# A change to a kernel

A Trainium2 kernel in Tile. Each change is traced through the code before it is run; then its result is given, and at the end why.

## The inputs

From the reference program:

~~~python
kernel_name = 'mk_gnn_resnorm_d2_gnn_r8_6564ee'
_drawn_inputs = setup_inputs
def setup_inputs(seed: int=0):
    np.random.seed(seed)
    _w = jnp.asarray
    def _rec_inputs():
        import jax
        import jax.numpy as jnp
        _gk = jax.random.key(seed)
        x = -0.000202 + 1 * jax.random.normal(jax.random.fold_in(_gk, 1), (12500, 256), jnp.float32)
        src = jax.random.randint(jax.random.fold_in(_gk, 2), (200000,), 0, 12500, jnp.int32)
        dst = jax.random.randint(jax.random.fold_in(_gk, 3), (200000,), 0, 12500, jnp.int32)
        _o = jnp.argsort(dst, stable=True)
        src = src[_o]
        dst = dst[_o]
        return (x, src, dst)
    x, src, dst = _rec_inputs()
    def _L0_gnn_setup():
        import jax, jax.numpy as jnp
        import numpy as np
        N_NODES = 3125
        N_EDGES = 50000
        D = 256
        key = jax.random.key(seed)
        k1, k2, k3, k4, k5 = jax.random.split(key, 5)
        feat = jax.random.normal(k1, (N_NODES, D), dtype=jnp.float32)
        src = jax.random.randint(k2, (N_EDGES,), 0, N_NODES, dtype=jnp.int32)
        dst = jax.random.randint(k3, (N_EDGES,), 0, N_NODES, dtype=jnp.int32)
        a = float(np.sqrt(6.0 / (D + D)))
        W1 = jax.random.uniform(k4, (D, D), minval=-a, maxval=a, dtype=jnp.float32)
        W2 = jax.random.uniform(k5, (D, D), minval=-a, maxval=a, dtype=jnp.float32)
        b = jnp.zeros((D,), dtype=jnp.float32)
        return {'feat': feat, 'W1': W1, 'W2': W2, 'b': b, 'src': src, 'dst': dst}
    _L0_gnn_all = _L0_gnn_setup()
    _L0_gnn_in = {k: v for k, v in _L0_gnn_all.items() if k in ('W1', 'W2', 'b')}
    del _L0_gnn_all
    def _L1_gnn_setup():
        import jax, jax.numpy as jnp
        import numpy as np
        N_NODES = 12500
        N_EDGES = 200000
        IN_DIM = 256
        OUT_DIM = 256
        key = jax.random.key(seed)
        k1, k2, k3 = jax.random.split(key, 3)
        x = jax.random.normal(k1, (N_NODES, IN_DIM), dtype=jnp.float32)
        limit = 0.1 * np.sqrt(6.0 / (IN_DIM + OUT_DIM))
        W = jax.random.uniform(k2, (OUT_DIM, IN_DIM), dtype=jnp.float32, minval=-limit, maxval=limit)
        b = jnp.zeros((OUT_DIM,), dtype=jnp.float32)
        edge_index = jax.random.randint(k3, (2, N_EDGES), 0, N_NODES, dtype=jnp.int64)
        return {'x': x, 'W': W, 'b': b, 'edge_index': edge_index}
    _L1_gnn_all = _L1_gnn_setup()
    _L1_gnn_in = {k: v for k, v in _L1_gnn_all.items() if k in ('W', 'b')}
    del _L1_gnn_all
    return {'x': x, 'src': src, 'dst': dst, 'L0_gnn_W1': _L0_gnn_in['W1'], 'L0_gnn_W2': _L0_gnn_in['W2'], 'L0_gnn_b': _L0_gnn_in['b'], 'L1_gnn_W': _L1_gnn_in['W'], 'L1_gnn_b': _L1_gnn_in['b']}
def setup_inputs(seed=0):
    import zlib
    import numpy as np
    out = dict(_drawn_inputs(seed))
    spreads = {'L0_gnn_b': (0.0, 0.8), 'L1_gnn_b': (0.0, 0.1)}
    factors = {'L0_gnn_W2': 3.893}
    for name, (base, spread) in spreads.items():
        noise = np.random.default_rng([zlib.crc32(name.encode()), seed]).standard_normal(out[name].shape)
        drawn = base * np.exp(spread * noise) if base else spread * noise
        out[name] = jnp.asarray(drawn.astype(out[name].dtype))
    for name, factor in factors.items():
        out[name] = (out[name] * factor).astype(out[name].dtype)
    return out
~~~

## The kernel

This version passes the check below. Parts that the changes do not touch are left out, as marked.

~~~python
from contextlib import ExitStack
import numpy as np
import concourse.bass as bass
import concourse.tile as tile
from concourse import mybir
from concourse._compat import with_exitstack
F32 = mybir.dt.float32
F16 = mybir.dt.float16
I32 = mybir.dt.int32
ALU = mybir.AluOpType
AF = mybir.ActivationFunctionType
AX = mybir.AxisListType
PS = bass.MemoryType.PSUM
DR = bass.MemoryType.DRAM
N = 12500
E = 200000
D = 256
P = 128
NT = (N + P - 1) // P
NPAD = NT * P
NCH = (E + P - 1) // P
NQ = (NCH + P - 1) // P
LOSC = 2048.0
BIG = 3.6e9
ECH = 125
EIT = E // ECH
HC = 100
SB = 5
NSA = 22
SMP = 32
DBG = {}
PTAB = (1, 4)
VTAB = ()
SEG = 4
NPIECE = 8
NBUILD = 11
LEAD = 5
DV1 = 0.12
DV2 = 0.45
ZSIG = 5.0
NP1 = 56
NP2 = 48
KS = 68
GB = 4
GU = 2
LAU = 5
WGRP = 0.6
WBUILD = 0.35
WBUILD0 = 0.8
WEXP = 0.3
SH1 = 0.0
SH2 = 0.0
PB = 4
PC = 18
PCAP = PC * P
NG = 25
NS = 32 * NT
def rows_of(t):
    return min(P, N - t * P)
def seg_windows():
    nn = SEG * P
# ... lines 62 to 67 left out
    for k in range(KS):
        e0, e1 = k * P, (k + 1) * P - 1
        lo = int(np.searchsorted(up[1:], e0, side="right"))
        hi = int(np.searchsorted(dn[:nn], e1, side="right")) - 1
        lo = max(0, min(lo, nn - 1))
        hi = max(lo, min(hi, nn - 1))
        win.append((lo // 32, hi // 32))
    return win
WIN = seg_windows()
MW = 32 * max(b - a + 1 for a, b in WIN)
FIRST, LAST = {}, {}
# ... lines 79 to 108 left out
def gnn_kernel(ctx, tc, x, src, dst, W1, W2, b0, W, b1, c_16, c_32, c_sel, c_tri, out):
    nc = tc.nc
    V, A, T_, G_ = nc.vector, nc.scalar, nc.tensor, nc.gpsimd
    cp = ctx.enter_context(tc.tile_pool(name="const", bufs=1))
    dp = ctx.enter_context(tc.tile_pool(name="dram", bufs=1, space=DR))
    tab1 = dp.tile([N, 2 * D], F16, name="tab1")
    tab2 = dp.tile([N, 2 * D], F16, name="tab2")
    x1d = dp.tile([N, D], F32, name="x1d")
    k16 = cp.tile([P, sum(w for _, w in C16)], F16, name="k16")
    nc.sync.dma_start(k16, c_16)
    k32 = cp.tile([P, sum(w for _, w in C32)], F32, name="k32")
# ... lines 120 to 133 left out
    ones = cp.tile([P, 1], F32, name="ones")
    V.memset(ones, 1.0)
    ones16 = cp.tile([P, 1], F16, name="ones16")
    V.memset(ones16, 1.0)
    w1s = cp.tile([P, 2, D], F32, name="w1s")
    w2s = cp.tile([P, 2, D], F32, name="w2s")
    wts = cp.tile([P, 2, D], F32, name="wts")
    b0s = cp.tile([P, D], F32, name="b0s")
    b1s = cp.tile([P, D], F32, name="b1s")
    NSEG = NP1 // SEG
    NPE = NT - NP2
    NPBT = (NPE + PB - 1) // PB
    srcI = cp.tile([P, NSEG * KS], I32, name="srcI")
    drelP = cp.tile([P, NSEG * KS, 2], F16, name="drelP")
    dslP = cp.tile([P, NPE, NG, 2], F16, name="dslP")
    ovS = cp.tile([P, NPBT], I32, name="ovS")
    ovD = cp.tile([P, NPBT, 2], F16, name="ovD")
    ssl = dp.tile([NPE, NT, 32], F16, name="ssl")
    starts = cp.tile([1, NT + NSEG], I32, name="starts")
    r = cp.tile([P, NT], F32, name="r")
    r2k = cp.tile([P, NT], F32, name="r2k")
    rlo = cp.tile([P, NT], F32, name="rlo")
    mask = cp.tile([P, NT], F32, name="mask")
    deg = cp.tile([P, NT], F32, name="deg")
    V.memset(deg, 0.0)
    rdeg = cp.tile([P, NT], F32, name="rdeg")
    bfac = cp.tile([P, NT], F32, name="bfac")
    eps = cp.tile([P, 1], F32, name="eps")
    V.memset(eps, 1e-5)
    mxs = cp.tile([P, NT], F32, name="mxs")
    V.memset(mxs, 0.0)
    bad = cp.tile([1, 1], I32, name="bad")
    TG = 7
    Tt = [cp.tile([P, min(TG, NT - t0), 2 * D], F16, name=f"T{t0}") for t0 in range(0, NT, TG)]
    V.memset(Tt[-1][64:, (NT - 1) % TG], 0.0)
    def trow(b):
        return Tt[b // TG][:, b % TG]
    def pairs(ap, g, h):
        return ap[:, :, None, :].to_broadcast([P, g, h, 2])
    def iot(ap, g, h):
        return ap.rearrange("p (h t) -> p h t", t=2)[:, None].to_broadcast([P, g, h, 2])
    def halves(ap):
        return ap.rearrange("p c (h t) -> p c h t", t=2)
    def xrow(b):
        return Tt[b // TG][:, b % TG].bitcast(F32)
    def load_x(t0):
        xt = Tt[t0 // TG].bitcast(F32)
        g = min(TG, NT - t0)
        gf = g if t0 + g < NT else g - 1
        nc.scalar.dma_start(xt[:, :gf], x[t0 * P:(t0 + gf) * P].rearrange("(g p) d -> p g d", p=P))
        if gf < g:
            nc.scalar.dma_start(xt[:N - (NT - 1) * P, gf], x[(NT - 1) * P:N])
    xgroups = list(range(0, NT, TG))
    with tc.tile_pool(name="p0", bufs=2) as p0, \
            tc.tile_pool(name="oh", bufs=2) as ohp, \
            tc.tile_pool(name="selp", bufs=1) as selp, \
            tc.tile_pool(name="p0ps", bufs=2, space=PS) as pp, \
            tc.tile_pool(name="dfps", bufs=3, space=PS) as dfp, \
            tc.tile_pool(name="hps", bufs=1, space=PS) as hp:
        sel = selp.tile([P, ECH, HC], F16, name="sel")
        for c0 in range(0, ECH, 25):
            nc.scalar.dma_start(sel[:ECH + 1, c0:c0 + 25].rearrange("p c h -> p (c h)"), c_sel[:, c0 * HC:(c0 + 25) * HC])
        wl = selp.tile([P, 2, D], F32, name="wl")
        dall = selp.tile([P, EIT], I32, name="dall")
        def side_loads():
            nc.scalar.dma_start(w1s, W1.rearrange("(k p) n -> p k n", p=P))
            nc.scalar.dma_start(w2s, W2.rearrange("(k p) n -> p k n", p=P))
            nc.scalar.dma_start(b0s, b0[None, :].to_broadcast([P, D]))
            nc.scalar.dma_start(b1s, b1[None, :].to_broadcast([P, D]))
            nc.scalar.dma_start(wl, W.rearrange("(o p) i -> p o i", p=P))
            nc.scalar.dma_start(dall[:ECH], dst.rearrange("(p c) -> p c", p=ECH))
        def side_work():
            for ib in range(2):
                wps = pp.tile([P, D], F32, name="wps", tag="tp")
# ... lines 208 to 211 left out
            dsm = selp.tile([P, ns], I32, name="dsm")
            V.tensor_single_scalar(dsm[:ECH], dall[:ECH].rearrange("p (a b) -> p a b", b=SMP)[:, :, 0], 7,
                                   op=ALU.logical_shift_right)
            dsf = selp.tile([P, ns, 2], F16, name="dsf")
            V.tensor_copy(dsf[:ECH], dsm[:ECH, :, None].to_broadcast([ECH, ns, 2]))
            cmp = selp.tile([P, ns, NT], F16, name="cmp")
            V.tensor_tensor(out=halves(cmp)[:ECH], in0=pairs(dsf, ns, NT // 2)[:ECH], in1=iot(iota16[:, :NT], ns, NT // 2)[:ECH],
                            op=ALU.is_lt)
            cps = hp.tile([1, NT], F32, name="cps")
            for i in range(ns):
                T_.matmul(cps, ones16[:ECH], cmp[:ECH, i], start=(i == 0), stop=(i == ns - 1))
            sf = selp.tile([1, NT], F32, name="sf")
# ... lines 224 to 228 left out
        hist = hp.tile([P, NT], F32, name="hist")
        hth = hp.tile([P, HC], F32, name="hth")
# ... lines 231 to 233 left out
        for q in range(nq):
            nr = min(ECH, EIT - q * ECH)
            e0 = q * ECH * ECH
            sl = p0.tile([P, ECH], I32, name="sl", bufs=4)
            nc.sync.dma_start(sl[:nr], src[e0:e0 + nr * ECH].rearrange("(c e) -> c e", e=ECH))
            hiI = p0.tile([P, ECH], I32, name="hiI")
            loI = p0.tile([P, ECH], I32, name="loI")
            V.tensor_single_scalar(hiI[:nr], sl[:nr], 7, op=ALU.logical_shift_right)
            V.tensor_single_scalar(loI[:nr], sl[:nr], 127, op=ALU.bitwise_and)
            hi = p0.tile([P, ECH], F16, name="hi")
            lo = p0.tile([P, ECH], F16, name="lo")
# ... lines 245 to 249 left out
            tp = pp.tile([P, 2, P], F16, name="tp", tag="tp")
# ... lines 251 to 253 left out
            lP = p0.tile([P, ECH, 2], F16, name="lP")
            V.tensor_copy(lP[:ECH, :nr], tp[:ECH, 0, :nr, None].to_broadcast([ECH, nr, 2]))
            if nd:
                hP = p0.tile([P, ECH, 2], F16, name="hP")
                V.tensor_copy(hP[:ECH, :nd], tp[:ECH, 1, na * SB:nr, None].to_broadcast([ECH, nd, 2]))
                ohh = ohp.tile([P, ECH - NSA * SB, NT], F16, name="ohh")
# ... lines 260 to 263 left out
            def ahead(sb):
                ohl = ohp.tile([P, SB, P], F16, name="ohl", bufs=5)
# ... lines 266 to 269 left out
                if sb < na:
                    df = dfp.tile([P, SB * HC], F32, name="df")
                    T_.matmul(df[:ECH], hi[:ECH + 1], sel[:ECH + 1, sb * SB:(sb + 1) * SB].rearrange("p c h -> p (c h)"),
                              start=True, stop=True)
                    th = ohp.tile([P, SB, HC], F16, name="th", bufs=4)
# ... lines 275 to 292 left out
        hd = selp.tile([P, NT], F32, name="hd")
        hcp = selp.tile([P, HC], F32, name="hcp")
# ... lines 295 to 302 left out
    def transposes(pool, dstt, srcs, R):
        ps = pool.tile([P, len(srcs) * 2, P], F32, name="zTp", tag="zm")
        for j, s in enumerate(srcs):
            for h in range(2):
                T_.transpose(ps[:, 2 * j + h, :R], s[:R, h * P:(h + 1) * P], ident[:R, :R])
        A.copy(dstt[:, :, :R], ps[:, :, :R])
    def drain(gen):
        try:
            while True:
                next(gen)
        except StopIteration as s_:
            return s_.value
    def ln_stats(np_, z, R):
        st = np_.tile([P, 6], F32, name="st")
        V.bn_stats(st[:R], z[:R])
        mv = np_.tile([P, 2], F32, name="mv")
        V.bn_aggr(mv[:R], st[:R])
        rs = np_.tile([P, 1], F32, name="rs")
        A.activation(rs[:R], mv[:R, 1:2], AF.Sqrt, bias=eps[:R])
        V.reciprocal(rs[:R], rs[:R])
        return mv, rs
    def node1(np_, zps, ops, xt, rS, mk, R):
        z1 = np_.tile([P, D], F32, name="z1")
        V.tensor_tensor(out=z1[:R], in0=xt[:R], in1=rS[:R], op=ALU.add)
        z2 = np_.tile([P, D], F32, name="z2")
        V.tensor_tensor(out=z2[:R], in0=xt[:R], in1=rS[:R], op=ALU.mult)
        yield
        zT = np_.tile([P, 4, P], F32, name="zT", tag="zT")
        transposes(zps, zT, [z1, z2], R)
        yield
        ops_ = ops.tile([P, D], F32, name="mm", tag="zm")
# ... lines 334 to 337 left out
        e = np_.tile([P, D], F32, name="e", tag="e")
# ... lines 339 to 341 left out
        sq = np_.tile([P, D], F16, name="sqe", tag="sqe")
        ss = np_.tile([P, 1], F32, name="ss")
# ... lines 344 to 348 left out
        z = np_.tile([P, D], F32, name="z", tag="z")
# ... lines 350 to 352 left out
    def node2(np_, zps, ops, x1t, S2, rd, bf, R):
        zT = np_.tile([P, 2, P], F32, name="zT2", tag="zT")
        transposes(zps, zT, [S2], R)
        yield
        mm = ops.tile([P, D], F32, name="mm", tag="zm")
# ... lines 358 to 360 left out
        u = np_.tile([P, D], F32, name="u", tag="z1")
        V.scalar_tensor_tensor(u[:R], b1s[:R], bf, x1t[:R], op0=ALU.mult, op1=ALU.add)
        z = np_.tile([P, D], F32, name="zz", tag="z")
# ... lines 364 to 366 left out
        o = np_.tile([P, D], F32, name="o", tag="z2")
        V.tensor_scalar(o[:R], z[:R], mv[:R, 0:1], rs[:R], op0=ALU.subtract, op1=ALU.mult)
        return o
    with tc.tile_pool(name="gath", bufs=8) as gp, tc.tile_pool(name="mp", bufs=10) as mp, \
            tc.tile_pool(name="noda", bufs=1) as npa, tc.tile_pool(name="nodb", bufs=1) as npb, \
            tc.tile_pool(name="one", bufs=1) as o1, \
            tc.tile_pool(name="two", bufs=2) as o2, \
            tc.tile_pool(name="gsb", bufs=3) as gsb, \
            tc.tile_pool(name="sps", bufs=2, space=PS) as sp, \
            tc.tile_pool(name="spe", bufs=1, space=PS) as spe, \
            tc.tile_pool(name="gps", bufs=3, space=PS) as gps, \
            tc.tile_pool(name="zps", bufs=1, space=PS) as zps, \
            tc.tile_pool(name="tps", bufs=1, space=PS) as tps:
        xts = {}
        def nload(lay, np_, t):
            R = rows_of(t)
            xt = np_.tile([P, D], F32, name="xt", tag="xt", bufs=2)
            nc.sync.dma_start(xt[:R], (x if lay == 0 else x1d)[t * P:t * P + R])
            xts[t] = xt
        def fn1(np_, t, S):
            R = rows_of(t)
            c = slice(t, t + 1)
            xt = xts.pop(t)
            sq = np_.tile([P, D], F16, name="sqx", tag="sqe")
            A.activation(sq[:R], xt[:R], AF.Square, accum_out=mxs[:R, t:t + 1])
            V.tensor_scalar(mask[:R, c], deg[:R, c], 0.5, None, op0=ALU.is_gt)
            sl = np_.tile([P, D], F32, name="slo", tag="e")
            A.activation(sl[:R], S[:R, D:], AF.Copy, scale=rlo[:R, c])
            rS = np_.tile([P, D], F32, name="rS", tag="z")
# ... lines 396 to 399 left out
            x1t = np_.tile([P, D], F32, name="x1t", tag="z2")
            V.tensor_scalar(x1t[:R], z[:R], mv[:R, 0:1], rs[:R], op0=ALU.subtract, op1=ALU.mult)
            row = np_.tile([P, 2, D], F16, name="row2")
            A.copy(row[:R, 0], x1t[:R])
            d = np_.tile([P, D], F32, name="dif", tag="z1")
# ... lines 405 to 408 left out
        def fn2(np_, t, S):
            R = rows_of(t)
# ... lines 411 to 415 left out
            sl = np_.tile([P, D], F32, name="slo2", tag="e")
            A.activation(sl[:R], S[:R, D:], AF.Copy, scale=1.0 / LOSC)
            S2 = np_.tile([P, D], F32, name="S2", tag="z")
# ... lines 419 to 423 left out
        def start_reg(i, top):
            if not chain:
                return nc.sync.value_load(starts[0:1, i:i + 1], min_val=0, max_val=top)
            with tc.issue_after(chain[-1].ins):
                return nc.sync.value_load(starts[0:1, i:i + 1], min_val=0, max_val=top)
        gens = {}
        def step(t):
            g = gens.get(t)
            if g is not None and next(g, 0) == 0:
                gens.pop(t)
        def begin(t, g):
            gens[t] = g
            step(t)
        def seg_prep(s):
            rv = start_reg(NT + s, E - KS * P)
            sl = o1.tile([P, P], I32, name="ssl_")
            dl = o1.tile([P, P], I32, name="sdl_")
            nc.sync.dma_start(sl[:KS], src[bass.ds(rv, KS * P)].rearrange("(c e) -> c e", e=P))
            chain.append(nc.sync.dma_start(dl[:KS], dst[bass.ds(rv, KS * P)].rearrange("(c e) -> c e", e=P)))
            sf = o1.tile([P, P], F32, name="ssf")
            A.copy(sf[:KS], sl[:KS])
            df = o1.tile([P, P], F16, name="sdf")
            V.tensor_scalar(df[:KS], dl[:KS], base[:KS], float(s * SEG * P), op0=ALU.subtract, op1=ALU.subtract)
            ps = tps.tile([P, P], F32, name="pt", tag="pt")
            T_.transpose(ps[:, :KS], sf[:KS], ident[:KS, :KS])
            V.tensor_copy(srcI[:, s * KS:(s + 1) * KS], ps[:, :KS])
            pd = tps.tile([P, P], F16, name="pd", tag="pt")
            T_.transpose(pd[:, :KS], df[:KS], ident16[:KS, :KS])
            V.tensor_copy(drelP[:, s * KS:(s + 1) * KS], pd[:, :KS, None].to_broadcast([P, KS, 2]))
        def pool_stream(lay, nseg):
# ... lines 454 to 456 left out
            def masks(s, b):
                k0 = b * GB
                c0 = s * KS + k0
                wb = 32 * max(WIN[k][1] - WIN[k][0] + 1 for k in range(k0, k0 + GB))
                m = mp.tile([P, GB, MW], F16, name="M")
                V.tensor_tensor(out=halves(m[:, :, :wb]), in0=iot(iota16[:, :wb], GB, wb // 2),
                                in1=pairs(drelP[:, c0:c0 + GB], GB, wb // 2), op=ALU.is_equal)
                M[s, b] = m
            def front(s, u):
                c0 = s * KS + u * GU
                rt = gp.tile([P, GU, 2 * D], F16, name="rowt")
                Rw[s, u] = rt
                for i in range(GU):
                    G_.indirect_dma_start(out=rt[:, i], out_offset=None, in_=tab[:, :],
                                          in_offset=bass.IndirectOffsetOnAxis(ap=srcI[:, c0 + i:c0 + i + 1], axis=0),
                                          bounds_check=N - 1, oob_is_err=False)
            def degs(s, i):
                t = s * SEG + i
                dg = tps.tile([P, 1], F32, name="dg", tag="pt")
                for blk in range(4 * i, 4 * i + 4):
                    for k in range(FIRST[blk], LAST[blk] + 1):
                        o = 32 * (blk - WIN[k][0])
                        T_.matmul(dg[32 * (blk % 4):32 * (blk % 4) + 32], M[s, k // GB][:, k % GB, o:o + 32], ones16,
                                  start=(k == FIRST[blk]), stop=(k == LAST[blk]))
                V.tensor_copy(deg[:, t:t + 1], dg)
            def back(s, u):
                for i in range(GU):
                    k = u * GU + i
                    for blk in range(WIN[k][0], WIN[k][1] + 1):
                        t, j = s * SEG + blk // 4, blk % 4
                        if t not in S:
                            S[t] = sp.tile([P, 2 * D], F32, name="S")
                            nload(lay, npb, t)
                        o = 32 * (blk - WIN[k][0])
                        T_.matmul(S[t][32 * j:32 * j + 32], M[s, k // GB][:, k % GB, o:o + 32], Rw[s, u][:, i],
                                  start=(k == FIRST[blk]), stop=(k == LAST[blk]))
            NU = KS // GU
            units = [(s, u) for s in range(nseg) for u in range(NU)]
            tile_last = [max(LAST[4 * i + j] for j in range(4)) // GU for i in range(SEG)]
            for n in range(len(units) + LAU):
                if n < len(units):
                    s, u = units[n]
                    if lay == 0 and u == NU // 2 and s + 1 < nseg:
                        L.append((0, lambda s=s: seg_prep(s + 1)))
                    if u % (GB // GU) == 0:
                        L.append((0, lambda s=s, b=u * GU // GB: masks(s, b)))
                    L.append((1, lambda s=s, u=u: front(s, u)))
                    if lay == 0:
                        for i in range(SEG):
                            if tile_last[i] == u:
                                L.append((0, lambda s=s, i=i: degs(s, i)))
                if n >= LAU:
                    s, u = units[n - LAU]
                    L.append((0, lambda s=s, u=u: back(s, u)))
                    for i in range(SEG):
                        if tile_last[i] == u:
                            L.append((0, lambda t=s * SEG + i: begin(t, fn(npb, t, S.pop(t)))))
                            pend += [s * SEG + i] * NPIECE
                    if pend:
                        L.append((0, lambda t=pend.pop(0): step(t)))
            L.extend((0, lambda t=t: step(t)) for t in pend)
            return L
        def bsize(pb):
            return min(PB, NPE - pb * PB)
        prep = {}
        def pe_load(pb):
            n = bsize(pb)
            sI = o2.tile([P, PB, PC], I32, name="psI")
            dI = o2.tile([P, PB, PC], I32, name="pdI")
            if n < PB:
                V.memset(sI, 0)
                V.memset(dI, 0)
            for i in range(n):
                t = NP2 + pb * PB + i
                rv = start_reg(t, E - PCAP)
                nc.sync.dma_start(sI[:, i], src[bass.ds(rv, PCAP)].rearrange("(p c) -> p c", c=PC))
                chain.append(nc.sync.dma_start(dI[:, i], dst[bass.ds(rv, PCAP)].rearrange("(p c) -> p c", c=PC)))
            prep[pb] = dict(s=sI, d=dI)
        def pe_prep(pb):
            t0 = NP2 + pb * PB
            q = prep[pb]
            n = bsize(pb)
            dl = o1.tile([P, PB, PC], F32, name="pdl")
            V.scalar_tensor_tensor(dl, q["d"], float(t0 * P), off, op0=ALU.subtract, op1=ALU.subtract)
            v = o1.tile([P, PB, PC], F32, name="pv")
            V.tensor_scalar(v, dl, 0.0, None, op0=ALU.is_ge)
            V.scalar_tensor_tensor(v, dl, 128.0, v, op0=ALU.is_lt, op1=ALU.mult)
            if n < PB:
                V.memset(v[:, n:], 0.0)
            hI = o1.tile([P, PB, PC], I32, name="phI")
            V.tensor_single_scalar(hI, q["s"], 7, op=ALU.logical_shift_right)
            bP = o2.tile([P, PB, PC, 2], F16, name="pbP")
            V.scalar_tensor_tensor(bP, v[:, :, :, None].to_broadcast([P, PB, PC, 2]), -512.0,
                                   hI[:, :, :, None].to_broadcast([P, PB, PC, 2]), op0=ALU.mult, op1=ALU.add)
            b16 = o2.tile([P, PB, PC], F16, name="pb16")
            V.tensor_copy(b16, bP[:, :, :, 0])
            lI = o1.tile([P, PB, PC], I32, name="plI")
            V.tensor_single_scalar(lI, q["s"], 127, op=ALU.bitwise_and)
            lP = o2.tile([P, PB, PC, 2], F16, name="plP")
            V.tensor_scalar(lP, lI[:, :, :, None].to_broadcast([P, PB, PC, 2]), 1.0, None, op0=ALU.add)
            dP = o2.tile([P, PB, PC, 2], F16, name="pdP")
            V.tensor_scalar(dP, dl[:, :, :, None].to_broadcast([P, PB, PC, 2]), 1.0, None, op0=ALU.add)
            code = o2.tile([P, PB, PC], F32, name="pcode")
            V.scalar_tensor_tensor(code, q["s"], 1024.0, dl, op0=ALU.mult, op1=ALU.add)
            V.scalar_tensor_tensor(code, code, 1.0, off, op0=ALU.add, op1=ALU.add)
            V.tensor_tensor(out=code, in0=code, in1=v, op=ALU.mult)
            rk = o2.tile([P, PB, PC], F32, name="prk")
            if n < PB:
                V.memset(rk, 0.0)
            q.update(b=bP, b16=b16, l=lP, dp=dP, code=code, rk=rk)
        def pe_build(pb, i):
            q = prep[pb]
            oh = o1.tile([P, PC, NT], F16, name="pohb")
            V.tensor_tensor(out=halves(oh[:, :, :NT]), in0=iot(iotab, PC, NT // 2), in1=pairs(q["b"][:, i], PC, NT // 2),
                            op=ALU.is_equal)
            pf = tps.tile([P, NT], F32, name="pf", tag="pt")
            for c in range(PC):
                T_.matmul(pf, triu16, oh[:, c, :NT], start=(c == 0), stop=(c == PC - 1))
            rs = o1.tile([P, PC], F32, name="prs")
            jk = o1.tile([P, NT], F16, name="pjk")
            for c in range(PC):
                if c % 3 == 0:
                    yield
                V.scalar_tensor_tensor(jk, pf, 1.0, oh[:, c, :NT], op0=ALU.mult, op1=ALU.mult, accum_out=rs[:, c:c + 1])
            yield
            eq = o1.tile([P, PC, PC], F16, name="peq")
            V.tensor_tensor(out=halves(eq), in0=iot(q["b16"][:, i], PC, PC // 2), in1=pairs(q["b"][:, i], PC, PC // 2),
                            op=ALU.is_equal)
            V.tensor_tensor(out=eq, in0=eq, in1=low, op=ALU.mult)
            wr = o1.tile([P, PC], F32, name="pwr")
            V.tensor_reduce(wr, eq, axis=AX.X, op=ALU.add)
            V.tensor_tensor(out=q["rk"][:, i], in0=wr, in1=rs, op=ALU.add)
            yield
            n = pb * PB + i
            rP = o1.tile([P, PC, 2], F16, name="prP")
            V.tensor_copy(rP, q["rk"][:, i, :, None].to_broadcast([P, PC, 2]))
            ohr = o1.tile([P, PC, 32], F16, name="pohr")
            V.tensor_tensor(out=halves(ohr), in0=iot(iota16[:, :32], PC, 16), in1=pairs(rP, PC, 16), op=ALU.is_equal)
            rh = o1.tile([P, PC, 64], F16, name="prh")
            V.tensor_tensor(out=halves(rh[:, :, :32]), in0=halves(ohr), in1=pairs(q["l"][:, i], PC, 16), op=ALU.mult)
            V.tensor_tensor(out=halves(rh[:, :, 32:]), in0=halves(ohr), in1=pairs(q["dp"][:, i], PC, 16), op=ALU.mult)
            yield
            sd = tps.tile([P, 64], F32, name="sd", tag="pt")
            for c in range(PC):
                T_.matmul(sd[:NT], oh[:, c, :NT], rh[:, c], start=(c == 0), stop=(c == PC - 1))
            s16 = o2.tile([P, 64], F16, name="ps16")
            A.copy(s16[:NT], sd[:NT])
            nc.sync.dma_start(ssl[n], s16[:NT, :32])
            yield
            dd = tps.tile([P, NG], F32, name="dd", tag="pt")
            for j in range(4):
                T_.matmul(dd[32 * j:32 * j + 32], s16[:NT, 32:], ej[:NT, j], start=True, stop=True)
            A.copy(dslP[:, n], dd[:, :, None].to_broadcast([P, NG, 2]))
        def pe_ovf(pb):
            q = prep[pb]
            sc = o1.tile([P, PB, PC], F32, name="psc")
            V.scalar_tensor_tensor(sc, q["rk"], 31.5, q["code"], op0=ALU.is_gt, op1=ALU.mult)
            m8 = o1.tile([P, 8], F32, name="pm8")
            V.max(out=m8, in_=sc.rearrange("p a b -> p (a b)"))
            pr = o1.tile([P, 8], F32, name="ppr")
            cn = o1.tile([P, 1], F32, name="pcn")
            c16 = o1.tile([P, 1], F16, name="pc16")
            V.tensor_scalar(pr, m8, 0.5, None, op0=ALU.is_gt)
            V.tensor_reduce(cn, pr, axis=AX.X, op=ALU.add)
            po = tps.tile([P, 1], F32, name="po", tag="pt")
            V.tensor_copy(c16, cn)
            T_.matmul(po, triu16, c16, start=True, stop=True)
            sb = o1.tile([P, 1], F32, name="psb")
            V.tensor_copy(sb, po)
            KO = 4
            pc = tps.tile([P, 1], F32, name="pc", tag="pt")
            for k in range(KO):
                oo = o1.tile([P, P], F32, name="poo")
                V.tensor_scalar(oo, iota16[:, :P], sb, float(k), op0=ALU.subtract, op1=ALU.is_equal)
                T_.matmul(pc, oo, m8[:, k:k + 1], start=(k == 0), stop=(k == KO - 1))
            ci = o1.tile([P, 1], I32, name="pci")
            V.tensor_scalar(ci, pc, 1.0, None, op0=ALU.subtract)
            cm = o1.tile([P, 1], I32, name="pcm")
            V.tensor_scalar(cm, pc, 1.0, 0.0, op0=ALU.subtract, op1=ALU.max)
            V.tensor_single_scalar(ovS[:, pb:pb + 1], cm, 10, op=ALU.logical_shift_right)
            V.tensor_single_scalar(cm, ci, 1023, op=ALU.bitwise_and)
            V.tensor_copy(ovD[:, pb], cm.to_broadcast([P, 2]))
            prep.pop(pb)
        ov = {}
        def ov_gather(lay, pb):
            g = o1.tile([P, 2 * D], F16, name="ovg")
            G_.indirect_dma_start(out=g, out_offset=None, in_=(tab1 if lay == 0 else tab2)[:, :],
                                  in_offset=bass.IndirectOffsetOnAxis(ap=ovS[:, pb:pb + 1], axis=0),
                                  bounds_check=N - 1, oob_is_err=False)
            m = o1.tile([P, 1, PB * P], F16, name="ovm")
            V.tensor_tensor(out=halves(m), in0=iot(iota16, 1, PB * P // 2), in1=pairs(ovD[:, pb:pb + 1], 1, PB * P // 2),
                            op=ALU.is_equal)
            ov[pb] = (g, m)
        ex = {}
        HG = ((0, 13), (13, NG))
        def expand(n, h):
            g0, g1 = HG[h]
            s0, s1 = P * g0, min(P * g1, NS)
            bc = o2.tile([P, 13 * P], F16, name="bc", bufs=3)
            nc.sync.dma_start(bc[:, :s1 - s0], ssl[n].rearrange("b r -> (b r)")[s0:s1][None, :].to_broadcast([P, s1 - s0]))
            V.tensor_scalar(bc[:, :s1 - s0], bc[:, :s1 - s0], pid1, None, op0=ALU.is_equal)
            od = o2.tile([P, 13, P], F16, name="od", bufs=2)
            V.tensor_tensor(out=halves(od[:, :g1 - g0]), in0=iot(iota1, g1 - g0, 64),
                            in1=pairs(dslP[:, n, g0:g1], g1 - g0, 64), op=ALU.is_equal)
            ex[n, h] = (bc, od)
        dgp = {}
        def pe_deg(n, h):
            pb, i = divmod(n, PB)
            t = NP2 + n
            bc, od = ex[n, h]
            g0, g1 = HG[h]
            if h == 0:
                dgp[n] = tps.tile([P, 2], F32, name="dg2", tag="pt")
            for g in range(g0, g1):
                K = min(P, (NT - 4 * g) * 32)
                T_.matmul(dgp[n][:, h:h + 1], od[:K, g - g0], ones16[:K], start=(g == g0), stop=(g == g1 - 1 and h == 0))
            if h == 1:
                T_.matmul(dgp[n][:, 1:2], ov[pb][1][:, 0, i * P:(i + 1) * P], ones16, start=False, stop=True)
                V.tensor_reduce(deg[:, t:t + 1], dgp.pop(n), axis=AX.X, op=ALU.add)
        cur = {}
        def group(lay, n, g, ei):
            h = int(g >= HG[1][0])
            bc, od = ex[n, h]
            g0 = HG[h][0]
            K = min(P, (NT - 4 * g) * 32)
            gp_ = gps.tile([P, 2 * D], F32, name="Gp")
            for j in range(4):
                b = 4 * g + j
                if b < NT:
                    T_.matmul(gp_[32 * j:32 * j + 32], bc[:, 32 * b - P * g0:32 * b - P * g0 + 32], trow(b), start=True, stop=True)
            gs = gsb.tile([P, 2 * D], F16, name="Gs")
            if ei:
                V.tensor_copy(gs[:K], gp_[:K])
            else:
                A.copy(gs[:K], gp_[:K])
            if g == 0:
                cur[n] = spe.tile([P, 2 * D], F32, name="Spe")
                nload(lay, npa, NP2 + n)
            T_.matmul(cur[n], od[:K, g - g0], gs[:K], start=(g == 0), stop=False)
        def finish(lay, n):
            pb, i = divmod(n, PB)
            g, m = ov[pb]
            S = cur.pop(n)
            T_.matmul(S, m[:, 0, i * P:(i + 1) * P], g, start=False, stop=True)
            begin(NP2 + n, (fn1 if lay == 0 else fn2)(npa, NP2 + n, S))
        builds = {}
        def bstep(n):
            g = builds.get(n)
            if g is None:
                g = builds[n] = pe_build(*divmod(n, PB))
            next(g, None)
        def pe_stream(lay, order, build, dvf):
            todo = []
            for n in order:
                f = []
                if n in build:
                    pb, i = divmod(n, PB)
                    if i == 0:
                        f += [(1, lambda pb=pb: pe_load(pb)), (1, lambda pb=pb: pe_prep(pb))]
                    f += [(WBUILD0 if n < order[0] + PB and lay == 0 else WBUILD, lambda n=n: bstep(n))] * NBUILD
                    if i == bsize(pb) - 1:
                        f.append((1, lambda pb=pb: pe_ovf(pb)))
                todo.append(f)
            first = min((k for k, f in enumerate(todo) if f), default=len(order))
            slot = [[] for _ in range(len(order) + 1)]
            for k, f in enumerate(todo):
                at = k - LEAD
                if first == 0 and k < PB:
                    at = -1 if k < 2 else 0
                slot[max(at + 1, 0 if k < 2 else 1)] += f
            def front(k):
                if k >= len(order):
                    return []
                n = order[k]
                pb, i = divmod(n, PB)
                f = [(0, lambda pb=pb: ov_gather(lay, pb))] if i == 0 and k else []
                for h in range(2):
                    f.append((WEXP, lambda n=n, h=h: expand(n, h)))
                return f
            def late(k):
                if lay or k >= len(order):
                    return []
                return [(0.4, lambda n=order[k], h=h: pe_deg(n, h)) for h in range(2)]
            pro = slot[0] + front(0)
            L = []
            for k, n in enumerate(order):
                gr = [(WGRP, lambda n=n, g=g: group(lay, n, g, int((g + 1) * dvf) > int(g * dvf))) for g in range(NG)]
                nd = [(0, lambda t=NP2 + order[k - 1]: step(t))] * NPIECE if k else []
                parts = [gr, front(k + 1), slot[k + 1], nd]
                L += merge(parts)
                if k == 0:
                    L += [(0, lambda pb=n // PB: ov_gather(lay, pb))]
                L += late(k) + [(0, lambda n=n: finish(lay, n))]
            L += [(0, lambda t=NP2 + order[-1]: step(t))] * NPIECE
            return pro, L
        def wmerge(sa, sb, shift):
            ta, tb = sum(w for w, _ in sa), sum(w for w, _ in sb)
            out_, i, j, pa, pb = [], 0, 0, 0.0, 0.0
            while i < len(sa) or j < len(sb):
                if j >= len(sb) or (i < len(sa) and pa / ta <= shift + pb / tb):
                    out_.append(sa[i][1])
                    pa += sa[i][0]
                    i += 1
                else:
                    out_.append(sb[j][1])
                    pb += sb[j][0]
                    j += 1
            return out_
        def merge(streams):
            out_, pos = [], [0] * len(streams)
            tot = sum(map(len, streams))
            for _ in range(tot):
                c = min((k for k in range(len(streams)) if pos[k] < len(streams[k])),
                        key=lambda k: (pos[k] + 0.5) / len(streams[k]))
                out_.append(streams[c][pos[c]])
                pos[c] += 1
            return out_
        def flags():
            fl = o1.tile([P, NT], F32, name="fl")
            V.tensor_scalar(fl, mxs, BIG, None, op0=ALU.is_lt)
            fs = o1.tile([P, 2], F32, name="fs")
# ... lines 778 to 783 left out
            fp = tps.tile([1, 2], F32, name="fp", tag="pt")
            T_.matmul(fp, ones, fs, start=True, stop=True)
            f2 = o1.tile([1, 2], F32, name="f2")
            V.tensor_scalar(f2[:, 0:1], fp[:, 0:1], P * NT - 0.5, None, op0=ALU.is_lt)
            V.tensor_scalar(f2[:, 1:2], fp[:, 1:2], float(E), None, op0=ALU.not_equal)
            V.tensor_tensor(out=bad, in0=f2[:, 0:1], in1=f2[:, 1:2], op=ALU.max)
        n1 = NP1 - NP2
        def table(t):
            R = rows_of(t)
            row = trow(t)
            y2 = gp.tile([P, GU, 2 * D], F16, name="rowt")[:, 0].bitcast(F32)
            if t % 7 in PTAB:
                G_.tensor_scalar(y2[:R], xrow(t)[:R], r2k[:R, t:t + 1], None, op0=ALU.mult)
            elif t % 7 in VTAB:
                V.tensor_scalar(y2[:R], xrow(t)[:R], r2k[:R, t:t + 1], None, op0=ALU.mult)
            else:
                A.activation(y2[:R], xrow(t)[:R], AF.Copy, scale=r2k[:R, t:t + 1])
            A.activation(row[:R, :D], y2[:R], AF.Copy, scale=1.0 / LOSC)
            V.scalar_tensor_tensor(row[:R, D:], row[:R, :D], -LOSC, y2[:R], op0=ALU.mult, op1=ALU.add)
            if t % TG == TG - 1 or t == NT - 1:
                ti = t // TG
                t0 = ti * TG
                g = t - t0 + 1 - int(R < P)
                nc.sync.dma_start(tab1[t0 * P:(t0 + g) * P].rearrange("(g p) d -> p g d", p=P), Tt[ti][:, :g])
                if R < P:
                    nc.sync.dma_start(tab1[t * P:t * P + R], row[:R])
        pro, rest = pe_stream(0, list(range(n1, NPE)), set(range(n1, NPE)), DV1)
        for f in merge([[lambda t=t: table(t) for t in range(NT)], [lambda: seg_prep(0)] + [f for _, f in pro]]):
            f()
        for f in wmerge(rest, pool_stream(0, NP1 // SEG), SH1):
            f()
        flags()
        for ti, t0 in enumerate(range(0, NT, TG)):
            g = min(TG, NT - t0)
            gf = g if t0 + g < NT else g - 1
            nc.sync.dma_start(Tt[ti][:, :gf], tab2[t0 * P:(t0 + gf) * P].rearrange("(g p) d -> p g d", p=P))
            if gf < g:
                nc.sync.dma_start(Tt[ti][:N - (NT - 1) * P, gf], tab2[(NT - 1) * P:N])
# ... lines 822 to 825 left out
def general_path(tc, nc, dp, cp, bad, x, src, dst, r, ident, c_tri, b0s, b1s, node1, node2, drain, out):
    C = D + 1
    ytab = dp.tile([N, C], F32, name="ytab")
    acc = dp.tile([N, C], F32, name="acc")
    rd = dp.tile([N, 1], F32, name="rd")
    flag = nc.values_load(bad[0:1, 0:1], min_val=0, max_val=1)
    NF = NT - 1
    with tc.If(flag > 0):
        with tc.tile_pool(name="f", bufs=1) as f, tc.tile_pool(name="fz", bufs=1, space=PS) as fz, \
                tc.tile_pool(name="fo", bufs=1, space=PS) as fo, tc.tile_pool(name="fq", bufs=1, space=PS) as fq:
            tri = f.tile([P, P], F32, name="tri")
            nc.sync.dma_start(tri, c_tri)
            for t in range(NT):
                R = rows_of(t)
                nc.sync.dma_start(rd[t * P:t * P + R], r[:R, t:t + 1])
            def each_tile(fn):
                with tc.For_i(0, NF * P, P) as o:
                    fn(o, P)
                fn(NF * P, N - NF * P)
            def sl(ap, o, R):
                return ap[bass.ds(o, R)] if not isinstance(o, int) else ap[o:o + R]
            def prep(o, R):
                xt = f.tile([P, D], F32, name="fx")
                nc.sync.dma_start(xt[:R], sl(x, o, R))
                rc = f.tile([P, 1], F32, name="frc")
                nc.sync.dma_start(rc[:R], sl(rd, o, R))
                y = f.tile([P, C], F32, name="fy")
                nc.vector.memset(y, 1.0)
                nc.vector.tensor_scalar(y[:R, :D], xt[:R], rc[:R], None, op0=ALU.mult)
                nc.sync.dma_start(sl(ytab, o, R), y[:R])
                clear(o, R)
            def clear(o, R):
                zr = f.tile([P, C], F32, name="fzr")
                nc.vector.memset(zr, 0.0)
                nc.sync.dma_start(sl(acc, o, R), zr[:R])
            def edges():
                with tc.For_i(0, E, ECH) as o:
                    si = f.tile([P, 1], I32, name="fsi")
                    di = f.tile([P, 1], I32, name="fdi")
                    nc.sync.dma_start(si[:ECH], src[bass.ds(o, ECH)].rearrange("(p o) -> p o", o=1))
                    nc.sync.dma_start(di[:ECH], dst[bass.ds(o, ECH)].rearrange("(p o) -> p o", o=1))
                    df = f.tile([P, 1], F32, name="fdf")
                    nc.vector.tensor_copy(df[:ECH], di[:ECH])
                    db = f.tile([P, P], F32, name="fdb")
                    nc.vector.tensor_copy(db[:ECH, :ECH], df[:ECH].to_broadcast([ECH, ECH]))
                    dT = fq.tile([P, P], F32, name="fdT")
                    nc.tensor.transpose(dT[:ECH, :ECH], db[:ECH, :ECH], ident[:ECH, :ECH])
                    A = f.tile([P, P], F32, name="fA")
                    nc.vector.tensor_scalar(A[:ECH, :ECH], dT[:ECH, :ECH], df[:ECH], None, op0=ALU.is_equal)
                    B = f.tile([P, P], F32, name="fB")
                    nc.vector.tensor_tensor(out=B[:ECH, :ECH], in0=A[:ECH, :ECH], in1=tri[:ECH, :ECH], op=ALU.mult)
                    cb = f.tile([P, 1], F32, name="fcb")
                    nc.vector.tensor_reduce(cb[:ECH], B[:ECH, :ECH], axis=AX.X, op=ALU.add)
                    wf = f.tile([P, 1], F32, name="fwf")
                    nc.vector.scalar_tensor_tensor(wf[:ECH], cb[:ECH], 65536.0, df[:ECH], op0=ALU.mult, op1=ALU.add)
                    wi = f.tile([P, 1], I32, name="fwi")
                    nc.vector.tensor_copy(wi[:ECH], wf[:ECH])
                    G = f.tile([P, C], F32, name="fG")
# ... lines 884 to 887 left out
                    cur = f.tile([P, C], F32, name="fcur")
# ... lines 889 to 892 left out
                    tot = fq.tile([P, C], F32, name="ftot")
                    nc.tensor.matmul(tot[:ECH], A[:ECH, :ECH], G[:ECH], start=True, stop=True)
                    nw = f.tile([P, C], F32, name="fnw")
# ... lines 896 to 899 left out
            def fin1(o, R):
                xt = f.tile([P, D], F32, name="fx")
                nc.sync.dma_start(xt[:R], sl(x, o, R))
                rc = f.tile([P, 1], F32, name="frc")
                nc.sync.dma_start(rc[:R], sl(rd, o, R))
                S = f.tile([P, C], F32, name="fS")
                nc.sync.dma_start(S[:R], sl(acc, o, R))
                mk = f.tile([P, 1], F32, name="fmk")
                nc.vector.tensor_scalar(mk[:R], S[:R, D:], 0.5, None, op0=ALU.is_gt)
                rS = f.tile([P, D], F32, name="frS")
                nc.vector.tensor_scalar(rS[:R], S[:R, :D], rc[:R], None, op0=ALU.mult)
                z, mv, rs = drain(node1(f, fz, fo, xt, rS, mk[:R], R))
                y = f.tile([P, C], F32, name="fy")
# ... lines 913 to 915 left out
            def fin2(o, R):
                xt = f.tile([P, C], F32, name="fx2")
                nc.sync.dma_start(xt[:R], sl(ytab, o, R))
                S = f.tile([P, C], F32, name="fS")
                nc.sync.dma_start(S[:R], sl(acc, o, R))
                g1 = f.tile([P, 1], F32, name="fg1")
                nc.vector.tensor_scalar(g1[:R], S[:R, D:], 1.0, None, op0=ALU.add)
                nc.vector.reciprocal(g1[:R], g1[:R])
                g2 = f.tile([P, 1], F32, name="fg2")
                nc.vector.tensor_tensor(out=g2[:R], in0=g1[:R], in1=S[:R, D:], op=ALU.mult)
                o_ = drain(node2(f, fz, fo, xt[:, :D], S, g1[:R], g2[:R], R))
                nc.sync.dma_start(sl(out, o, R), o_[:R])
# ... lines 928 to 933 left out
_INS = ["x", "src", "dst", "L0_gnn_W1", "L0_gnn_W2", "L0_gnn_b", "L1_gnn_W", "L1_gnn_b"]
_OUTS = [((N, D), "float32")]
def kernel(**inputs):
# ... lines 937 to 946 left out
    for name, a in arrays.items():
        args.append(nc.dram_tensor(name, a.shape, _mybir.dt.from_np(a.dtype), kind="ExternalInput").ap())
    for i, (shape, dtype) in enumerate(_OUTS):
        dt = _mybir.dt.from_np(np.dtype(dtype))
        args.append(nc.dram_tensor(f"out_{i}_dram", shape, dt, kind="ExternalOutput").ap())
# ... lines 952 to 957 left out
~~~

## The check

Each version is built for the chip and then run in the instruction-level simulator with its race detector on. The run must end, and the outputs must be finite and agree with the reference within bounds. A version can fail by a data race, a semaphore race, a deadlock, NaN or inf, wrong values, a read of memory that it has not written, or a refusal by the build. The simulator fills memory that was never written with NaN and refuses most reads of bytes that still belong to an earlier tile. Tile gives a tile its slot at its first write; tiles of one tag take their slots in the order in which the code first writes them, while other ready work may be reordered; a deadlock over slots is found when the kernel is built.

## Change 1, to the kernel above

~~~diff
--- before.py
+++ after.py
@@ -142,7 +142,16 @@
     b1s = cp.tile([P, D], F32, name="b1s")
     NSEG = NP1 // SEG
     NPE = NT - NP2
-    NPBT = (NPE + PB - 1) // PB
+    n1 = NP1 - NP2
+    batches = []
+    for lo_, hi_, head in ((0, n1, PB), (n1, NPE, 2)):
+        n = lo_
+        while n < hi_:
+            w = min(head if n == lo_ else PB, hi_ - n)
+            batches.append((n, w))
+            n += w
+    NPBT = len(batches)
+    where = {n0 + i: (pb, i) for pb, (n0, w) in enumerate(batches) for i in range(w)}
     srcI = cp.tile([P, NSEG * KS], I32, name="srcI")
     drelP = cp.tile([P, NSEG * KS, 2], F16, name="drelP")
     dslP = cp.tile([P, NPE, NG, 2], F16, name="dslP")
@@ -517,7 +526,7 @@
             L.extend((0, lambda t=t: step(t)) for t in pend)
             return L
         def bsize(pb):
-            return min(PB, NPE - pb * PB)
+            return batches[pb][1]
         prep = {}
         def pe_load(pb):
             n = bsize(pb)
@@ -527,13 +536,13 @@
                 V.memset(sI, 0)
                 V.memset(dI, 0)
             for i in range(n):
-                t = NP2 + pb * PB + i
+                t = NP2 + batches[pb][0] + i
                 rv = start_reg(t, E - PCAP)
                 nc.sync.dma_start(sI[:, i], src[bass.ds(rv, PCAP)].rearrange("(p c) -> p c", c=PC))
                 chain.append(nc.sync.dma_start(dI[:, i], dst[bass.ds(rv, PCAP)].rearrange("(p c) -> p c", c=PC)))
             prep[pb] = dict(s=sI, d=dI)
         def pe_prep(pb):
-            t0 = NP2 + pb * PB
+            t0 = NP2 + batches[pb][0]
             q = prep[pb]
             n = bsize(pb)
             dl = o1.tile([P, PB, PC], F32, name="pdl")
@@ -587,7 +596,7 @@
             V.tensor_reduce(wr, eq, axis=AX.X, op=ALU.add)
             V.tensor_tensor(out=q["rk"][:, i], in0=wr, in1=rs, op=ALU.add)
             yield
-            n = pb * PB + i
+            n = batches[pb][0] + i
             rP = o1.tile([P, PC, 2], F16, name="prP")
             V.tensor_copy(rP, q["rk"][:, i, :, None].to_broadcast([P, PC, 2]))
             ohr = o1.tile([P, PC, 32], F16, name="pohr")
@@ -661,7 +670,7 @@
             ex[n, h] = (bc, od)
         dgp = {}
         def pe_deg(n, h):
-            pb, i = divmod(n, PB)
+            pb, i = where[n]
             t = NP2 + n
             bc, od = ex[n, h]
             g0, g1 = HG[h]
@@ -694,7 +703,7 @@
                 nload(lay, npa, NP2 + n)
             T_.matmul(cur[n], od[:K, g - g0], gs[:K], start=(g == 0), stop=False)
         def finish(lay, n):
-            pb, i = divmod(n, PB)
+            pb, i = where[n]
             g, m = ov[pb]
             S = cur.pop(n)
             T_.matmul(S, m[:, 0, i * P:(i + 1) * P], g, start=False, stop=True)
@@ -703,17 +712,17 @@
         def bstep(n):
             g = builds.get(n)
             if g is None:
-                g = builds[n] = pe_build(*divmod(n, PB))
+                g = builds[n] = pe_build(*where[n])
             next(g, None)
         def pe_stream(lay, order, build, dvf):
             todo = []
             for n in order:
                 f = []
                 if n in build:
-                    pb, i = divmod(n, PB)
+                    pb, i = where[n]
                     if i == 0:
                         f += [(1, lambda pb=pb: pe_load(pb)), (1, lambda pb=pb: pe_prep(pb))]
-                    f += [(WBUILD0 if n < order[0] + PB and lay == 0 else WBUILD, lambda n=n: bstep(n))] * NBUILD
+                    f += [(WBUILD0 if n < order[0] + 8 and lay == 0 else WBUILD, lambda n=n: bstep(n))] * NBUILD
                     if i == bsize(pb) - 1:
                         f.append((1, lambda pb=pb: pe_ovf(pb)))
                 todo.append(f)
@@ -721,14 +730,14 @@
             slot = [[] for _ in range(len(order) + 1)]
             for k, f in enumerate(todo):
                 at = k - LEAD
-                if first == 0 and k < PB:
-                    at = -1 if k < 2 else 0
-                slot[max(at + 1, 0 if k < 2 else 1)] += f
+                if first == 0 and k < 8:
+                    at = k // 2 - 1
+                slot[at + 1] += f
             def front(k):
                 if k >= len(order):
                     return []
                 n = order[k]
-                pb, i = divmod(n, PB)
+                pb, i = where[n]
                 f = [(0, lambda pb=pb: ov_gather(lay, pb))] if i == 0 and k else []
                 for h in range(2):
                     f.append((WEXP, lambda n=n, h=h: expand(n, h)))
@@ -742,10 +751,10 @@
             for k, n in enumerate(order):
                 gr = [(WGRP, lambda n=n, g=g: group(lay, n, g, int((g + 1) * dvf) > int(g * dvf))) for g in range(NG)]
                 nd = [(0, lambda t=NP2 + order[k - 1]: step(t))] * NPIECE if k else []
+                if k == 0:
+                    L.append((0, lambda pb=where[n][0]: ov_gather(lay, pb)))
                 parts = [gr, front(k + 1), slot[k + 1], nd]
                 L += merge(parts)
-                if k == 0:
-                    L += [(0, lambda pb=n // PB: ov_gather(lay, pb))]
                 L += late(k) + [(0, lambda n=n: finish(lay, n))]
             L += [(0, lambda t=NP2 + order[-1]: step(t))] * NPIECE
             return pro, L
@@ -787,7 +796,6 @@
             V.tensor_scalar(f2[:, 0:1], fp[:, 0:1], P * NT - 0.5, None, op0=ALU.is_lt)
             V.tensor_scalar(f2[:, 1:2], fp[:, 1:2], float(E), None, op0=ALU.not_equal)
             V.tensor_tensor(out=bad, in0=f2[:, 0:1], in1=f2[:, 1:2], op=ALU.max)
-        n1 = NP1 - NP2
         def table(t):
             R = rows_of(t)
             row = trow(t)
~~~

### Trace

1. The hunks in order.
- `batches`, `NPBT`, `where`: NT = 98, NPE = 50, n1 = 8. Batches are (0,4), (4,4), (8,2), (10,4), (14,4) … (46,4), since 40 tiles after the head make ten batches. NPBT = 13, the same as the old (50+3)//4, so `ovS` and `ovD` keep their shapes.
- `bsize` returns `batches[pb][1]`; in `pe_load`, `pe_prep`, `pe_build` the base tile comes from `batches[pb][0]`. This touches `starts`, `psI`, `pdI`, `pv`, `prk` and the index into `ssl` and `dslP`.
- `pe_deg`, `finish`, `bstep`, `todo`, `front`: `where[n]` replaces `divmod`. This touches `ov[pb]` and the `ovm` column block.
- WBUILD0 covers the first 8 tiles; a merge weight only.
- `slot`: `at = k // 2 - 1` for the first 8 tiles when `first == 0`, and the `max(...)` clamp is gone.
- The first `ov_gather` moves ahead of the merge for k = 0. It reads `ovS`, `ovD` and `tab1`, and writes `ovg`, `ovm` (pool `o1`, one slot each).
- `n1` moves up; the value is the same.

2. Does `where` cover every tile with the right base? where[8] = (2,0), where[9] = (2,1), where[10] = (3,0), where[29] = (7,3), where[49] = (12,3). Batch 3 has t0 = 48+10 = 58, and `pe_load` reads `starts` for tiles 58..61. `dl` subtracts `t0 * P` and `off`, which depends only on the position in the batch. `pe_build` writes `ssl[n]` and `dslP[:, n]` at n = 10+i, and `expand(n, h)` reads the same n. `finish` takes `m[:, 0, i * P:(i + 1) * P]` with i ≤ 3, inside 512 columns.

3. The short batch is now pb = 2, the first user of the `o2` and `o1` slots. Are its unused columns written? `if n < PB: V.memset(sI, 0)` and the same for `dI` fill them. `V.memset(v[:, n:], 0.0)` zeroes the validity, so `code` is 0 there. `V.memset(rk, 0.0)` fills `rk` before `pe_ovf` reads all four columns. No unwritten byte reaches `sc`.

4. Slots for layer 0, with order = 8..49, k = n−8 and first = 0. k = 0,1 go to slot[0], k = 2,3 to slot[1], k = 4,5 to slot[2], k = 6,7 to slot[3]. From k = 8 on, at = k−5, so k = 8 goes to slot[4] and k = 41 to slot[37]. No index is negative. slot[0] runs in `pro`; slot[j] runs in iteration j−1. Batch 2 (k 0,1) is complete in `pro`, `pe_ovf(2)` included. Batch 3 (k 2..5) builds in iterations 0 and 1. Batch 4 (k 6..9) builds in iterations 2, 2, 3, 4. After that, tile k builds in iteration k−5.

5. Does `expand` read `ssl[n]` before it is written? `front(k+1)` runs in iteration k. Tiles k = 0,1 are built in `pro`, and `pro = slot[0] + front(0)` puts the expand after the builds. k = 2,3 are built in iteration 0 and expanded in iterations 1 and 2. k = 4,5 are built in iteration 1 and expanded in 3 and 4. k = 6,7 are built in 2 and expanded in 5 and 6. `pe_build` yields 6 + 4 = 10 times, so NBUILD = 11 steps reach the final `A.copy(dslP[:, n], ...)`. Every build is traced a full iteration before its expand.

6. The moved first gather: is `ovS[:, 2]` written? `pe_ovf(2)` is the last entry of todo[1], in `pro`, and `pro` is traced in full before `wmerge(rest, ...)`. The `tab1` stores come from `table(t)`, in the same earlier merge. The read follows its writers in trace order, and Tile records the dependency from tile access history.

7. Later gathers against `pe_ovf`. Batch 3: `pe_ovf(3)` ends slot[2], in iteration 1. `ov_gather(3)` is the first entry of `front(2)`, because where[10] has i = 0 and k = 2. `front(2)` also runs in iteration 1. Both are streams of one merge, `parts = [gr, front(k + 1), slot[k + 1], nd]`. Which comes first? `merge` picks the least `(pos + 0.5) / len`. `front(2)` has 3 entries, so the gather has key 0.5/3 = 0.167. slot[2] has 11 + 11 + 1 = 23 entries, so `pe_ovf(3)` has key 22.5/23 = 0.978. The gather is traced first. `wmerge` keeps the order inside `rest`. In the old schedule the second batch (k 4..7) had its `pe_ovf` in slot[3], iteration 2, and its gather in `front(4)`, iteration 3, one iteration later. That margin is gone.

8. What does the early gather read? `in_offset=bass.IndirectOffsetOnAxis(ap=ovS[:, pb:pb + 1], axis=0)` reads column 3 of `ovS`, and `pairs(ovD[:, pb:pb + 1], ...)` reads column 3 of `ovD`. The only printed writers are `V.tensor_single_scalar(ovS[:, pb:pb + 1], cm, 10, ...)` and `V.tensor_copy(ovD[:, pb], ...)` in `pe_ovf`. Neither tile has a memset at its allocation. At that point only column 2 is written. The later write in `pe_ovf(3)` is ordered after the read, as write after read. `oob_is_err=False` concerns the index value, and does not give the bytes a writer. This is a read of never-written SBUF on every schedule.

9. Could a slot cycle stop the build first? `ovg` and `ovm` have one slot. The gather for batch 3 is traced in iteration 1, before `late(1)` and `finish(9)`, which read batch 2's `ovg` and `ovm`. The new `ovm` write on VectorE waits for that release. The release needs `group(9, ·)`, `pe_deg(9)` and `finish(9)`. Those need `expand(9)`, traced in iteration 0, and the `Gs` copies, which use another tag. `pe_deg(9)` takes tag `pt` after the builds of k = 4,5 and `pe_ovf(3)`. The write in `pe_ovf(3)` to `ovS[:, 3]` waits for the gather's read of it, and the gather waits for the `ovg` slot, so for `finish(9)`. Is that a cycle? `pc` (tag `pt`) is released after `ci` and `cm` read it, ahead of the `ovS` write, so `dg2` gets its bank. A `pt` user in `seg_prep` or `degs` does not depend on `ovS`. The next `pcm` tile belongs to `pe_ovf(4)` in iteration 4, after `finish(9)`. The chain does not close.

10. The other batches. `pe_ovf(4)` is in iteration 4 and its gather in `front(6)`, iteration 5. For batch 5, k = 13 gives iteration 8 and the gather is in iteration 9. For batch 12, k = 41 gives iteration 36 and the gather is in iteration 37. Each has one iteration of margin. The two-slot `o2` tiles of batch 4 (iteration 2) reuse batch 2's slots, released in `pro`.

11. The layer 1 call to `pe_stream` lies in lines 822 to 825, which are left out. Without the clamp a negative `at + 1` would need a build at k < 4 with first > 0; the printed lines do not settle that, and it comes after layer 0.

12. One fault is certain: `ov_gather(0, 3)` reads `ovS[:, 3]` and `ovD[:, 3]` before `pe_ovf(3)` writes them, in iteration 1 of layer 0. Its later effect is lost overflow edges for tiles 58..61 in layer 0, or NaN in the mask input, but the read itself comes first. A slot deadlock was traced and does not close. The forecast is a failure by a read of unwritten memory, with wrong values as the fallback if that read is not flagged.

Verdict before the run: it reads memory that it has not written, or goes out of bounds (chance of passing: 5 in 100).

### Result

The version read memory that it had not written, or went out of bounds.

~~~text
RuntimeError: Attempt to read data for sbuf tensor ovS_79 (id: 18) accessed memory that's uninitialized
~~~

## Trying a fix

Step 8 found this fault, with step 7's merge keys: the message's `ovS_79` is `ovS`, whose column 3 `ov_gather(0, 3)` reads before `pe_ovf(3)` writes it. The cure emits each gather at its own iteration, once the overflow search is traced; `ovD` is covered too.

~~~diff
--- before.py
+++ after.py
@@ -738,6 +738,5 @@
                     return []
                 n = order[k]
-                pb, i = where[n]
-                f = [(0, lambda pb=pb: ov_gather(lay, pb))] if i == 0 and k else []
+                f = []
                 for h in range(2):
                     f.append((WEXP, lambda n=n, h=h: expand(n, h)))
@@ -752,8 +751,12 @@
                 gr = [(WGRP, lambda n=n, g=g: group(lay, n, g, int((g + 1) * dvf) > int(g * dvf))) for g in range(NG)]
                 nd = [(0, lambda t=NP2 + order[k - 1]: step(t))] * NPIECE if k else []
-                if k == 0:
-                    L.append((0, lambda pb=where[n][0]: ov_gather(lay, pb)))
+                fetch = [(0, lambda pb=where[n][0]: ov_gather(lay, pb))] if k == 0 or where[n][1] == 0 else []
+                hold = k == 0 and n in build and bsize(where[n][0]) > 2
+                if not hold:
+                    L += fetch
                 parts = [gr, front(k + 1), slot[k + 1], nd]
                 L += merge(parts)
+                if hold:
+                    L += fetch
                 L += late(k) + [(0, lambda n=n: finish(lay, n))]
             L += [(0, lambda t=NP2 + order[-1]: step(t))] * NPIECE
~~~

Batch 3 is now gathered at the start of iteration 2, after `pe_ovf(3)` in iteration 1 and after `finish(9)` frees `ovg` and `ovm`. A first batch of four built in its own stream is gathered after iteration 0's merge, because its `pe_ovf` sits in slot[1]; layer 1 likely could need that. No tile is added. The left-out layer 1 call, with the missing clamp, and slot order under the new weights remain the risks, smaller than the chance of a pass. Chance of passing: 80 in 100.

The patched version passed the check.

The run confirms that gathering after the overflow search removes the unwritten read; it was not run on a chip. The patch cures the fault and keeps the early first gather. Later batches give up their place in `front(k + 1)`, one iteration ahead, though only batch 3 needed that; moving its builds up a slot could be another mend. `hold` answers a guess at the left-out layer 1 call; no run tested that hunk alone.

## Why change 1 failed

`merge` emits the entry with the least `(pos[k] + 0.5) / len(streams[k])`, so a gather at the head of a short stream precedes a search at the end of a long one. Before the change, layer 0 traced the first batch's search inside iteration 0's merge and its gather after it, and each later batch's search at least one iteration before its gather. On a chip, stale `ovS` and `ovD` bytes would choose the overflow rows that `finish` adds into tiles 58..61 (not run). `pe_deg` counts with the same mask, and `flags` compares a sum with `E`, so `general_path` may recompute such a result; the lines that form the sum are left out.

The trace in hindsight. Steps 7 and 8 decided it; the keys 0.167 and 0.978 recount. Step 5's last sentence is too wide: tile k = 0 is built and expanded in `pro`, with no iteration between. The order there is right all the same, since `pro` lists the builds first and `merge` keeps the order within a stream.

Step 9 left one edge untraced. `V.tensor_copy(ovD[:, pb], ...)` waits for the `ovm` compare's read, which waits for `finish(9)`. That edge closes no cycle either, since nothing that `finish(9)` needs waits on that write. The failing version was built and its run started, so the build found no deadlock over slots; "The chain does not close" stands.

Step 11 rested on left-out lines. The patched version keeps the unclamped `slot[at + 1]` and passes, which closes that doubt in the simulator. No second fault showed.

To carry over. When a schedule change moves a producer to another slot of a list-merging scheduler, recompute the iteration of each producer and consumer. Where both fall into one `merge`, compare their keys to see which is traced first.
